# A change to a kernel

A Trainium2 kernel in raw Bass. Each change is traced through the code before it is run; then its result is given, and at the end why.

## The inputs

From the reference program:

~~~python
kernel_name = 'mk_flamingo_gated_d1_seqx_r4_b667d5'
~~~

The reference program's inputs, by name, type and shape:

~~~text
x: float32 [4, 512, 256]
ctx_1024: float32 [4, 1601, 256]
itok_BxS_0_511: int32 [4, 512]
g_xattn: float32 [1]
g_ffn: float32 [1]
L0_xattn_Wq: float32 [256, 256]
L0_xattn_Wkv: float32 [512, 256]
L0_xattn_Wo: float32 [256, 256]
L0_ffn_gate_w: float32 [8, 256]
L0_ffn_w1: float32 [8, 256, 1024]
L0_ffn_b1: float32 [8, 1024]
L0_ffn_w2: float32 [8, 1024, 256]
L0_ffn_b2: float32 [8, 256]
~~~

## The kernel

This version passes the check below. Parts that the changes do not touch are left out, as marked.

~~~python
from contextlib import ExitStack
import concourse.bass as bass
from concourse import mybir
P = 128
F32 = mybir.dt.float32
F16 = mybir.dt.float16
BF16 = mybir.dt.bfloat16
I32 = mybir.dt.int32
U8 = mybir.dt.uint8
U32 = mybir.dt.uint32
ALU = mybir.AluOpType
ACT = mybir.ActivationFunctionType
AX_X = mybir.AxisListType.X
HEADS, WIN, TOP_K = 16, 4, 2
EPS = 1e-5
MASKED = -3.0e38
X_SCALE, W_SCALE, H_SCALE = 64.0, 64.0, 4.0
W_UNSCALE = 1.0 / (H_SCALE * W_SCALE) / W_SCALE
def flamingo_layer(nc, x, ctx_in, seg, g_xattn, g_ffn, Wq, Wkv, Wo, gate_w, w1, b1, w2, b2, out):
    B, S, D = x.shape
    CTX = ctx_in.shape[1]
    E, _, F = w1.shape
    T = B * S // P
    TPB = S // P
    HD = D // HEADS
    KC = D // P
    FC = F // P
    NT = T * TOP_K + E - 1
    N_TOK = B * S
    CHUNKS = CTX // P
    UNITS = 4 * E
    UC = KC * F // 2
    assert TPB == 4 and KC == 2 and FC == 8 and T == 16 and UNITS == 2 * T and D == 256
    xd = nc.dram_tensor("tokens_split", (N_TOK + P, 2 * D), F16).ap()
    acc = nc.dram_tensor("rows_sum", (N_TOK + P, D), F32).ap()
    kvd = nc.dram_tensor("keys_values", (B * CTX, 2 * D), F32).ap()
# ... lines 37 to 46 left out
    with ExitStack() as ctx:
        def sb(name, shape, dt):
            return ctx.enter_context(nc.sbuf_tensor(name, shape, dt))
        def sem(name):
            return ctx.enter_context(nc.semaphore(name))
# ... lines 52 to 60 left out
        b1T = sb("b1T", [P, E * FC], F32)
# ... lines 62 to 73 left out
        ident16 = sb("ident16", [P, P], F16)
        before = sb("before", [P, P], F16)
# ... lines 76 to 129 left out
        def over(i, *dims, spare=spare):
            names = " ".join("abc"[:len(dims)])
            n = 1
            for d in dims:
                n *= d
            return spare[:, i:i + n].rearrange(f"p ({names}) -> p {names}", **dict(zip("abc", dims)))
# ... lines 136 to 153 left out
        r_end = sb("r_end", [P, E], F32)
# ... lines 155 to 169 left out
        slot_row = sb("slot_row", [P, NT], I32)
        slot_w = sb("slot_w", [P, NT], F32)
        l_cmp = over(0, NT, E, spare=kv_rest[0])
        l_e = flat_x2T[:, 2 * NT:3 * NT]
        tile_e = sb("tile_e", [P, NT], I32)
        gcol = sb("gcol", [P, 2, 1], I32)
        scol = sb("scol", [P, 2, 1], I32)
        sel0_16 = sel0.bitcast(F16)
        xg = [sel0_16[:, 512 * i:512 * i + 512] for i in range(2)]
        xT = [sel0_16[:, 1024 + 512 * i:1536 + 512 * i].rearrange("p (a c) -> p a c", a=4) for i in range(2)]
        y_sb = [sel0[:, 1024 + 256 * i:1280 + 256 * i] for i in range(2)]
        h32 = [sel1[:, 1024 * i:1024 * i + 1024] for i in range(2)]
        kv16 = kv_words.bitcast(F16)
        h_hi = [kv16[:, 1024 * i:1024 * i + 1024] for i in range(2)]
        h_lo = [kv16[:, 2048 + 1024 * i:3072 + 1024 * i] for i in range(2)]
        ps = ctx.enter_context(nc.psum_tensor("ps", [P, 8, 512], F32))
# ... lines 186 to 192 left out
        ps_x16 = ps[:, 0, :].bitcast(F16)
        ps_h = [ps[:, 1:3, :].rearrange("p a c -> p (a c)"), ps[:, 3:5, :].rearrange("p a c -> p (a c)")]
        ps_y = [ps[:, 5, :], ps[:, 6, :]]
# ... lines 196 to 206 left out
        block = ctx.enter_context(nc.Block())
        def wait(eng, name, value):
            if not isinstance(value, int) or value > 0:
                eng.wait_ge(s[name], value)
        def wait_apart(eng, name, value):
            wait(eng, name, value)
            if not isinstance(value, int):
                eng.sem_inc(s["unused"], 1)
        def half_count(t, parity):
            return 8 * (t - parity) + 16
        def attention_steps(eng, step, lead, lag):
            def fixed(t):
                step(t, t % 4, lambda d: 0 <= t + d < T)
            for t in range(-lead, 4):
                fixed(t)
            with eng.Fori(1, 3) as b:
                for k in range(4):
                    step(b * 4 + k, k, lambda d: True)
            for t in range(12, T + lag):
                fixed(t)
        def expert_steps(eng, step, lead, lag):
            def fixed(q):
                step(q, q % 2, lambda d: 0 <= q + d < NT)
            for q in range(-lead, 4):
                fixed(q)
            with eng.Fori(2, (NT - 4) // 2) as i:
                for k in range(2):
                    step(i * 2 + k, k, lambda d: True)
            for q in range((NT - 4) // 2 * 2, NT + lag):
                fixed(q)
        def at(v):
            return slice(v, v + 1) if isinstance(v, int) else bass.ds(v, 1)
        def tile_of(ap, v):
            return ap[:, at(v), :].rearrange("p o c -> p (o c)")
        def spread_mid(ap, n):
            return ap.rearrange("p (o c) -> p o c", o=1).to_broadcast([P, n, ap.shape[1]])
        def raw(u):
            return w_parts[:, at(u + 2), :, :].rearrange("p o a c -> p (o a c)").bitcast(F32)
        def part_of(u, a):
            return w_parts[:, at(u), a, :].rearrange("p o c -> p (o c)")
        def flag(eng):
            eng.wait_ge(s["seg_flag"], 1)
            return eng.value_load(general_i[0:1, 0:1], min_val=0, max_val=1)
        @block.sync
        def _(sp):
            sp.dma_start(segr_i[:, :], seg_tiles).then_inc(s["seg_in"], 16)
            sp.dma_start(seg_i, seg_row.to_broadcast([P, N_TOK])).then_inc(s["seg_in"], 16)
            sp.dma_start(wq_raw, Wq.rearrange("(o p) c -> p o c", p=P)).then_inc(s["wraw_in"], 16)
            sp.dma_start(wkv_raw, Wkv.rearrange("(o p) c -> p o c", p=P)).then_inc(s["wraw_in"], 16)
            sp.dma_start(wo_raw, Wo.rearrange("(o p) c -> p o c", p=P)).then_inc(s["wraw_in"], 16)
            sp.dma_start(ctx0, ctx_first).then_inc(s["ctx_in"], 16)
            sp.wait_ge(s["consts"], 6)
            sp.dma_start(xd[N_TOK:N_TOK + P, :], zeros[:, :]).then_inc(s["zero_out"], 16)
            sp.dma_start(acc[N_TOK:N_TOK + P, :], zeros.bitcast(F32)).then_inc(s["zero_out"], 16)
            def chunk(n, row):
                sp.dma_start(ctx_g, ctx_rows[bass.ds(row, P), :]).then_inc(s["g_ctx"], 16)
                sp.wait_ge(s["g_kv"], n + 1)
                sp.dma_start(kvd[bass.ds(row, P), :], kv_g).then_inc(s["g_stored"], 16)
                wait_apart(sp, "g_stored", n * 16 + 16)
            def weights_in(t, k):
                e = t // 2 if isinstance(t, int) else (t - k) // 2 + k // 2
                if k % 2 == 0:
                    src = w1_v[at(e), :, :, :].rearrange("o p k f -> p (o k) f")
                    shape = dict(k=KC)
                else:
                    src = w2_v[at(e), :, :, :].rearrange("o p c n -> p (o c) n")
                    shape = dict(k=FC)
                places = slice(2 * t + 2, 2 * t + 4) if isinstance(t, int) else bass.ds(t * 2 + 2, 2)
                dst = w_parts[:, places, :, :].rearrange("p u a c -> p (u a c)").bitcast(F32)\
                    .rearrange("p (k n) -> p k n", **shape)
                sp.dma_start(dst, src).then_inc(s[f"w_in{k}"], 16)
            for b in range(B):
                sp.wait_ge(s[f"x_in{b}"], 16)
            for t in range(4):
                weights_in(t, t)
            general = flag(sp)
            with sp.If(general > 0):
                sp.wait_ge(s["kv_done"], B)
                with sp.Fori(0, B) as b:
                    with sp.Fori(0, CHUNKS) as c:
                        chunk(b * (CHUNKS + 1) + c, b * CTX + c * P)
                    chunk(b * (CHUNKS + 1) + CHUNKS, b * CTX + (CTX - P))
            sp.wait_ge(s["seg_cast"], 1)
            def step(t, k, live):
                if live(4):
                    wait_apart(sp, f"w_in{k}", (t - k) * 4 + 16)
                    weights_in(t + 4, k)
                if live(-2):
                    wait_apart(sp, "xsplit_ok", t - 1)
                    sp.dma_start(xd_v[at(t - 2), :, :].rearrange("o p d -> p (o d)"),
                                 xsplit[:, k % 2, :]).then_inc(s[f"xd_out{k % 2}"], 16)
            attention_steps(sp, step, 0, 2)
            for b in range(B):
                sp.wait_ge(s["acc_ok"], TPB * (b + 1))
                sp.dma_start(acc_v[:, TPB * b:TPB * b + TPB, :],
                             xs[:, TPB * b:TPB * b + TPB, :]).then_inc(s["acc_out"], 16)
            sp.wait_ge(s["scattered"], 16 * NT)
            sp.dma_start(out_rows, acc[0:N_TOK, :]).then_inc(s["out_done"], 16)
            sp.wait_ge(s["out_done"], 16)
            for n in range(2):
                sp.wait_ge(s[f"xd_out{n}"], 16 * T // 2)
            sp.wait_ge(s["zero_out"], 32)
        @block.gpsimd
        def _(pool):
# ... lines 311 to 329 left out
            pool.wait_ge(s["aggr1"], T)
            pool.tensor_scalar(rstd1[:, :], mv1[:, :, 1], EPS, None, ALU.add).then_inc(s["var1"], 1)
            pool.wait_ge(s["var1"], 1)
            pool.tensor_tensor(rstd1[:, :], rstd1[:, :], half[:, :], ALU.pow).then_inc(s["rstd1_ok"], 1)
            general = flag(pool)
            def step(t, k, live):
                if live(1):
                    with pool.If(general > 0):
                        pool.wait_ge(s["g_stored"], 16 * B * (CHUNKS + 1))
                        pool.wait_ge(s["setup"], 1)
                        wait(pool, "aT_ps", t)
                        for j in range(WIN):
                            pool.tensor_copy(win_col[:, j, :], win_i[:, at(t + 1), j]).then_inc(s["g_col"], 1)
                        wait_apart(pool, "g_col", t * WIN + 2 * WIN)
                        for j in range(WIN):
                            pool.indirect_dma_start(sel[:, (k + 1) % 2, j, :], None, kvd,
                                                    bass.IndirectOffsetOnAxis(win_col[:, j, :], 0))\
                                .then_inc(s["g_rows"], 16)
                        pool.wait_ge(s["g_rows"], t * 16 * WIN + 32 * WIN)
                        for j in range(WIN):
                            pool.sem_inc(s["sel_ok"], 1)
                if live(-2):
                    pool.wait_ge(s["x2hi_ok"], t - 1)
                    n = k % 2
                    pool.tensor_tensor(xsplit[:, n, D:2 * D], x2[:, :], xsplit[:, n, 0:D], ALU.subtract)\
                        .then_inc(s["xsplit_ok"], 1)
                if live(0):
                    pool.wait_ge(s["prob_ok"], t + 1)
                    v = sel[:, k % 2, :, D:2 * D].rearrange("p j (h d) -> p j h d", d=HD)
                    pr = prob[:, k % 2, :, :].rearrange("p j (h o) -> p j h o", o=1).to_broadcast([P, WIN, HEADS, HD])
                    pool.tensor_tensor(v, v, pr, ALU.mult).then_inc(s["v_ok"], 1)
                if live(-1):
                    n = (k + 1) % 2
                    wait_apart(pool, "aggr2", t)
                    pool.tensor_scalar(var2[:, :], mv2[:, n, 1:2], EPS, X_SCALE ** -2, ALU.add, ALU.mult).then_inc(s["var2_ok"], 1)
                    pool.wait_ge(s["var2_ok"], t)
                    pool.tensor_tensor(rstd2[:, n, :], var2[:, :], half[:, 0:1], ALU.pow)\
                        .then_inc(s["rstd2_ok"], 1)
                if live(0):
                    pool.wait_ge(s["w_scaled"], t + 1)
                    pool.tensor_tensor(part_of(t * 2 + 1, 1), raw(t * 2 + 1), part_of(t * 2 + 1, 0), ALU.subtract)\
                        .then_inc(s["w_lo_ok1"], 1)
            attention_steps(pool, step, 1, 2)
            def add_b2(t):
                pool.wait_ge(s["b2_rows_ok"], t + 1)
                pool.tensor_tensor(xs[:, t, :], b2_rows[t % 4], xs[:, t, :], ALU.add).then_inc(s["acc_ok"], 1)
            for t in range(T):
                add_b2(t)
            for n in range(2):
                pool.wait_ge(s[f"xd_out{n}"], 16 * T // 2)
            pool.wait_ge(s["zero_out"], 32)
            pool.wait_ge(s["rt"], RT_LIST)
            def moe(q, k, live):
                if live(3):
                    n = (k + 1) % 2
                    wait(pool, f"gathered{n}", half_count(q + 1, n))
                    pool.tensor_copy(gcol[:, n, :], slot_row[:, at(q + 3)]).then_inc(s["gcol_ok"], 1)
                    wait(pool, "gcol_ok", q + 4)
                    wait_apart(pool, "xT_ps", q + 2)
                    pool.indirect_dma_start(xg[n], None, xd, bass.IndirectOffsetOnAxis(gcol[:, n, :], 0))\
                        .then_inc(s[f"gathered{n}"], 16)
                if live(-1):
                    n = (k + 1) % 2
                    if isinstance(q, int) and q == 1:
                        pool.wait_ge(s["acc_out"], 16 * B)
                    wait(pool, "scattered", q * 16 - 16)
                    pool.tensor_copy(scol[:, n, :], slot_row[:, at(q - 1)]).then_inc(s["scol_ok"], 1)
                    wait(pool, "scol_ok", q)
                    wait_apart(pool, "y_ok", q)
                    pool.indirect_dma_start(acc, bass.IndirectOffsetOnAxis(scol[:, n, :], 0), y_sb[n], None,
                                            compute_op=ALU.add).then_inc(s["scattered"], 16)
            expert_steps(pool, moe, 3, 1)
            pool.wait_ge(s["scattered"], 16 * NT)
        @block.scalar
        def _(act):
            act.dma_start(gates[:, 0:1], g_xattn.rearrange("(o n) -> o n", o=1).to_broadcast([P, 1]))\
# ... lines 406 to 419 left out
            act.activation(gateT[:, :, :].rearrange("p k c -> p (k c)"), ps_a[:, 0:KC * E], ACT.Copy)\
                .then_inc(s["small_T"], 1)
            act.activation(b1T[:, :], ps_a[:, 64:64 + E * FC], ACT.Copy).then_inc(s["small_T"], 1)
            for b in range(B):
                act.wait_ge(s["ctxT_ps"], b + 1)
# ... lines 425 to 434 left out
            def chunk(n):
                act.wait_ge(s["g_ctxT_ps"], n + 1)
                act.activation(ctxT_g.rearrange("p k c -> p (k c)"), ps_t[:, 0:256], ACT.Copy).then_inc(s["g_ctxT"], 1)
                act.wait_ge(s["g_kv_ps"], n + 1)
                act.activation(kv_g, ps_sel[:, 0, :], ACT.Copy).then_inc(s["g_kv"], 1)
# ... lines 440 to 442 left out
            def step(t, k, live):
                if live(1):
                    act.wait_ge(s["xnT_ps"], t + 2)
                    wait(act, "q_ps", t + 1)
                    act.activation(xnT[:, :, :].rearrange("p k c -> p (k c)"), ps_t[:, 0:256], ACT.Copy)\
                        .then_inc(s["xnT_ok"], 1)
                if live(-1):
                    act.wait_ge(s["aT_ps"], t)
                    wait(act, "o_ps", t - 1)
                    act.activation(aT[:, :, :].rearrange("p k c -> p (k c)"), ps_a[:, 0:256], ACT.Copy)\
                        .then_inc(s["aT_ok"], 1)
                if live(0):
                    act.wait_ge(s[f"w_in{k}"], (t - k) * 4 + 16)
                    wait_apart(act, "w_lo_ok0", t)
                    act.activation(part_of(t * 2, 0), raw(t * 2), ACT.Copy, scale=W_SCALE).then_inc(s["w_hi_ok0"], 1)
                if live(-2):
                    act.wait_ge(s["x2T_ps"], t - 1)
                    wait(act, "logit_ps", t - 2)
                    act.activation(x2T[:, :, :].rearrange("p k c -> p (k c)"), ps_t[:, 256:512], ACT.Copy)\
                        .then_inc(s["x2T_ok"], 1)
                if live(0):
                    act.wait_ge(s["shifted"], t + 1)
                    act.activation(prob[:, k % 2, :, :].rearrange("p j h -> p (j h)"),
                                   score[:, k % 2, :, :].rearrange("p j h -> p (j h)"), ACT.Exp,
                                   scale=float(HD) ** -0.5).then_inc(s["exped"], 1)
                if live(1):
                    with act.If(general < 1):
                        wait(act, "aT_ps", t)
                        for j in range(WIN):
                            act.wait_ge(s["sel_ps"], t * WIN + (WIN + j + 1))
                            act.activation(sel[:, (k + 1) % 2, j, :], ps_sel[:, j, :], ACT.Copy)\
                                .then_inc(s["sel_ok"], 1)
                if live(-2):
                    act.wait_ge(s["logit_ps"], t - 1)
                    act.activation(tile_of(logit, t - 2), ps_a[:, 256:256 + E], ACT.Copy, scale=1.0 / X_SCALE)\
                        .then_inc(s["logit_ok"], 1)
                if live(0):
                    act.wait_ge(s[f"w_in{k}"], (t - k) * 4 + 16)
                    wait_apart(act, "w_lo_ok1", t)
                    act.activation(part_of(t * 2 + 1, 0), raw(t * 2 + 1), ACT.Copy, scale=W_SCALE)\
                        .then_inc(s["w_hi_ok1"], 1)
                    wait_apart(act, "w_hi_ok1", t + 1)
                    act.activation(raw(t * 2 + 1), raw(t * 2 + 1), ACT.Copy, scale=W_SCALE)\
                        .then_inc(s["w_scaled"], 1)
            attention_steps(act, step, 1, 2)
            act.wait_ge(s["rt"], RT_SHIFT)
            act.activation(r_ex[:, :, :], r_tmp[:, :, :], ACT.Exp).then_inc(s["rt_exp"], 1)
            act.activation(var2[:, :], half[:, 0:1], ACT.Silu).then_inc(s["unused"], 1)
            for g in range(4):
                act.wait_ge(s["combT_ps"], g + 1)
# ... lines 493 to 497 left out
                act.activation(b2_rows[t % 4], b2_bank[t % 4][:, 0:D], ACT.Copy).then_inc(s["b2_rows_ok"], 1)
            def moe(q, k, live):
                if live(0):
                    e = act.value_load(tile_e[0:1, at(q)], min_val=0, max_val=E - 1)
                    biases = b1T[:, bass.ds(e * FC, FC)]
                    wait(act, "hlo_ok", q * 2 - 2)
                    for c in range(FC):
                        if c % 4 == 0:
                            act.wait_ge(s["h_ps"], q * 2 + (c // 4 + 1))
                        act.activation(h32[k][:, c * P:c * P + P], ps_h[k][:, c * P:c * P + P], ACT.Silu,
                                       bias=biases[:, c:c + 1], scale=1.0 / (X_SCALE * W_SCALE))\
                            .then_inc(s["silu_ok"], 1)
            act.wait_ge(s["rt"], RT_LIST)
            expert_steps(act, moe, 0, 0)
        @block.tensor
        def _(pe):
            pe.wait_ge(s["consts"], 8)
# ... lines 515 to 524 left out
            for c in range(KC):
                pe.transpose(ps_a[:, c * E:c * E + E], gate_raw[:, c * P:c * P + P], ident[0:E, 0:E])
            pe.transpose(ps_a[:, 64:64 + E * FC], b1_raw[:, :], ident[0:E * FC, 0:E * FC]).then_inc(s["ps_small"], 1)
            pe.wait_ge(s["seg_f"], 1)
            pe.wait_ge(s["wT"], 4)
# ... lines 530 to 544 left out
            def chunk(n):
                pe.wait_ge(s["g_ctx"], n * 16 + 16)
                for c in range(KC):
                    mm = pe.transpose(ps_t[:, P * c:P * c + P], ctx_g[:, c * P:c * P + P], ident[:, :])
                mm.then_inc(s["g_ctxT_ps"], 1)
                pe.wait_ge(s["g_ctxT"], n + 1)
                for c in range(KC):
                    mm = pe.matmul(ps_sel[:, 0, :], ctxT_g[:, c, :], WkvT[:, c, :], start=(c == 0), stop=(c == KC - 1))
                mm.then_inc(s["g_kv_ps"], 1)
# ... lines 554 to 557 left out
            def step(t, k, live):
                if live(1):
                    pe.wait_ge(s["xn_ok"], t + 2)
                    wait(pe, "xnT_ok", t + 1)
                    for c in range(KC):
                        mm = pe.transpose(ps_t[:, c * P:c * P + P], xn[:, c * P:c * P + P], ident[:, :])
                    mm.then_inc(s["xnT_ps"], 1)
                if live(-1):
                    pe.wait_ge(s["v_ok"], t)
                    wait(pe, "aT_ok", t - 1)
                    wait(pe, "logit_ok", t - 2)
                    for c in range(KC):
                        for j in range(WIN):
                            mm = pe.matmul(ps_a[:, c * P:c * P + P], sel[:, (k + 1) % 2, j, D + c * P:D + c * P + P],
                                           ident[:, :], start=(j == 0), stop=(j == WIN - 1))
                    mm.then_inc(s["aT_ps"], 1)
                if live(-2):
                    if live(1):
                        pe.wait_ge(s["xnT_ok"], t + 2)
                    pe.wait_ge(s["x2_ok"], t - 1)
                    for c in range(KC):
                        mm = pe.transpose(ps_t[:, 256 + c * P:256 + c * P + P], x2[:, c * P:c * P + P], ident[:, :])
                    mm.then_inc(s["x2T_ps"], 1)
                if live(-1):
                    pe.wait_ge(s["aT_ok"], t)
                    wait(pe, "x1_ok", t - 1)
                    for c in range(KC):
                        mm = pe.matmul(ps_o[:, 0:D], aT[:, c, :], WoT[:, c, :], start=(c == 0), stop=(c == KC - 1))
                    mm.then_inc(s["o_ps"], 1)
                if live(1):
                    with pe.If(general < 1):
                        pe.wait_ge(s["hot_ok"], t + 2)
                        for j in range(WIN):
                            wait(pe, "sel_ok", t * WIN + (j + 1))
                            for m in range(3):
                                if isinstance(t, int):
                                    rows = kv3[:, m, (t + 1) // TPB, :]
                                else:
                                    rows = kv3[:, m, bass.ds(pe_batch[0] + (1 if k == 3 else 0), 1), :]\
                                        .rearrange("p o c -> p (o c)")
                                mm = pe.matmul(ps_sel[:, j, :], onehot[:, (k + 1) % 2, j, :], rows,
                                               start=(m == 0), stop=(m == 2))
                            mm.then_inc(s["sel_ps"], 1)
                if live(-2):
                    pe.wait_ge(s["x2T_ok"], t - 1)
                    if live(-1):
                        pe.wait_ge(s["aT_ok"], t)
                    for c in range(KC):
                        mm = pe.matmul(ps_a[:, 256:256 + E], x2T[:, c, :], gateT[:, c, :],
                                       start=(c == 0), stop=(c == KC - 1))
                    mm.then_inc(s["logit_ps"], 1)
                if live(1):
                    pe.wait_ge(s["xnT_ok"], t + 2)
                    wait(pe, "kprod", t + 1)
                    for c in range(KC):
                        mm = pe.matmul(ps_q[:, 0:D], xnT[:, c, :], WqT[:, c, :], start=(c == 0), stop=(c == KC - 1))
                    mm.then_inc(s["q_ps"], 1)
            pe_batch = [None]
            def attention_pe():
                def fixed(t):
                    step(t, t % 4, lambda d: 0 <= t + d < T)
                for t in range(-1, 4):
                    fixed(t)
                with pe.Fori(1, 3) as b:
                    pe_batch[0] = b
                    for k in range(4):
                        step(b * 4 + k, k, lambda d: True)
                for t in range(12, T + 2):
                    fixed(t)
            attention_pe()
            pe.wait_ge(s["rt"], RT_PAIRS)
            m16 = r_m16[:, :, :].rearrange("p t e -> p (t e)")
            pe.matmul(ps_q[:, 0:P], before[:, :], m16, start=True, stop=True)
            pe.matmul(ps_q[:, P:2 * P], ones16[:, :], m16, start=True, stop=True).then_inc(s["rt_ps"], 1)
            pe.wait_ge(s["rt"], RT_COMB)
            for t in range(T):
                mm = pe.transpose(ps_sel[0:E, t // 4, (t % 4) * P:(t % 4) * P + P], r_comb[:, t, :], ident[:, :])
                if t % 4 == 3:
                    mm.then_inc(s["combT_ps"], 1)
            def b2_part(t):
                if t < 4:
                    pe.wait_ge(s["combT_ok"], 4)
                wait(pe, "b2_rows_ok", t - 3)
                pe.matmul(b2_bank[t % 4][:, 0:D], r_combT[:, t, :], b2_sb[:, :], start=True, stop=True)\
                    .then_inc(s["b2_ps"], 1)
            for t in range(T):
                b2_part(t)
            for n in range(2 * T):
                if n % T == 0:
                    pe.wait_ge(s["rt"], RT_HOT + n // T)
                mm = pe.matmul(ps_o[:, 0:3 * NT], row_hot[:, n, :],
                               col_val[:, n, :, :].rearrange("p i q -> p (i q)"),
                               start=(n == 0), stop=(n == 2 * T - 1))
            mm.then_inc(s["list_ps"], 1)
            pe.wait_ge(s["w_lo_ok0"], T)
            pe.wait_ge(s["w_lo_ok1"], T)
            pe.wait_ge(s["b2_rows_ok"], T)
            expert_of = [pe.alloc_register(f"expert_{n}") for n in range(2)]
            expert_before = [pe.alloc_register(f"expert_before_{n}") for n in range(2)]
            w_bytes = w_parts[:, :, :, :].rearrange("p u a c -> p (u a c)").bitcast(U8)
            def expert_byte(register):
                return pe.snap(pe.snap(register, min_val=0, max_val=E - 1) * (4 * 2 * UC * 2))
            def weights_at(first, unit, part, column, n):
                return w_bytes[:, bass.ds(first + (((unit * 2 + part) * UC + column) * 2), n * 2)].bitcast(F16)
            def moe(q, k, live):
                n = (k + 1) % 2
                if live(1):
                    if isinstance(q, int) and q == -1:
                        pe.reg_load(expert_of[n], tile_e[0:1, q + 1:q + 2])
                    up_first = expert_byte(expert_of[n])
                    pe.wait_ge(s["xT_ok"], q + 2)
                    wait(pe, "silu_ok", q * FC)
                if live(-1):
                    down_first = expert_byte(expert_before[n])
                    wait(pe, "y_ok", q - 2)
                for c in range(FC):
                    if live(1):
                        products = []
                        for kc in range(KC):
                            hi = weights_at(up_first, kc, 0, c * P, P)
                            lo = weights_at(up_first, kc, 1, c * P, P)
                            products += [(hi, xT[n][:, kc, :]), (hi, xT[n][:, KC + kc, :]), (lo, xT[n][:, kc, :])]
                        for i, (w, xx) in enumerate(products):
                            mm = pe.matmul(ps_h[n][:, c * P:c * P + P], w, xx, start=(i == 0),
                                           stop=(i == len(products) - 1))
                        if c % 4 == 3:
                            mm.then_inc(s["h_ps"], 1)
                    if live(-1):
                        if c % 4 == 0:
                            pe.wait_ge(s["hlo_ok"], q * 2 + (c // 4 - 1))
                        rhi = weights_at(down_first, KC + c // 4, 0, c % 4 * D, D)
                        rlo = weights_at(down_first, KC + c // 4, 1, c % 4 * D, D)
                        hi, lo = h_hi[n][:, c * P:c * P + P], h_lo[n][:, c * P:c * P + P]
                        pe.matmul(ps_y[n][:, 0:D], hi, rhi, start=(c == 0), stop=False)
                        pe.matmul(ps_y[n][:, 0:D], hi, rlo, start=False, stop=False)
                        mm = pe.matmul(ps_y[n][:, 0:D], lo, rhi, start=False, stop=(c == FC - 1))
                        if c == FC - 1:
                            mm.then_inc(s["y_ps"], 1)
                    if live(2) and c == FC // 2:
                        wait(pe, f"gathered{k}", half_count(q + 2, k))
                        wait(pe, "xT_ok", q + 2)
                        for h in range(4):
                            mm = pe.transpose(ps_x16[:, h * P:h * P + P], xg[k][:, h * P:h * P + P], ident16[:, :])
                        mm.then_inc(s["xT_ps"], 1)
                if k == 1:
                    for m in range(2):
                        if live(m):
                            pe.reg_mov(expert_before[(k + m) % 2], expert_of[(k + m) % 2])
                    if live(3):
                        both = slice(q + 2, q + 4) if isinstance(q, int) else bass.ds(q + 2, 2)
                        pe.reg_load([expert_of[1], expert_of[0]], tile_e[0:1, both])
            expert_steps(pe, moe, 2, 1)
        @block.vector
        def _(dve):
            v = nc.vector
            dve.wait_ge(s["consts"], 13)
            v.tensor_copy(ident16[:, :], ident[:, :]).then_inc(s["cast_consts"], 1)
            v.tensor_copy(iota[:, :], iota_i[:, :]).then_inc(s["cast_consts"], 1)
            v.tensor_copy(part[:, :], part_i[:, :]).then_inc(s["cast_consts"], 1)
            v.tensor_copy(tok16[:, :], tok_i[:, :]).then_inc(s["cast_consts"], 1)
            v.tensor_copy(iota16[:, :], iota_i[:, :]).then_inc(s["cast_consts"], 1)
            dve.wait_ge(s["cast_consts"], 5)
            v.tensor_scalar(pad_row[:, :], part[:, 0:1], float(N_TOK + 1), None, ALU.add).then_inc(s["cast_consts"], 1)
            dve.wait_ge(s["seg_in"], 32)
            v.tensor_copy(segr[:, :], segr_i[:, :]).then_inc(s["seg_f"], 1)
            v.tensor_scalar(seg16[:, :], seg_i, 2047.0, -8.0, ALU.min, ALU.max).then_inc(s["seg_cast"], 1)
            dve.wait_ge(s["seg_cast"], 1)
            v.tensor_reduce(seg_max[:, :], seg16[:, :], AX_X, ALU.max).then_inc(s["seg_cast"], 1)
            dve.wait_ge(s["seg_cast"], 2)
            v.tensor_scalar(general_i[:, :], seg_max[:, :], float(P), None, ALU.is_ge).then_inc(s["seg_flag"], 1)
            for b in range(B):
                dve.wait_ge(s[f"x_in{b}"], 16)
# ... lines 730 to 737 left out
            for j in range(WIN):
                v.tensor_scalar(mask[:, :, j], segt[:, :], float(j), MASKED, ALU.is_lt, ALU.mult)
                v.tensor_scalar(win_f[:, :, j], segt[:, :], float(-j), 0.0, ALU.add, ALU.max).then_inc(s["seg_cast"], 1)
            dve.wait_ge(s["seg_cast"], 3 + WIN)
            for b in range(B):
# ... lines 743 to 833 left out
            def link(ins):
                done[0] += 1
                ins.then_inc(s["rt"], 1)
                dve.wait_ge(s["rt"], done[0])
            def by_expert(ap):
                return ap.rearrange("p (t o) -> p t o", o=1).to_broadcast([P, T, E])
# ... lines 840 to 899 left out
            def over_tiles(value, n):
                return value.rearrange("p (n o) -> p n o", o=1).to_broadcast([P, value.shape[1], n])
# ... lines 902 to 914 left out
                dve.wait_ge(s[f"xd_out{n}"], 16 * T // 2)
            link(v.tensor_tensor(l_cmp[:, :, :], spread_mid(r_end[:, :], NT), tiles, ALU.is_le))
            link(v.tensor_reduce(l_e[:, :], l_cmp[:, :, :], AX_X, ALU.add))
            link(v.tensor_scalar(tile_e[:, :], l_e[:, :], float(E - 1), None, ALU.min))
            dve.wait_ge(s["list_ps"], 1)
            link(v.tensor_scalar(l_empty[:, :], ps_o[:, 0:NT], 0.5, pad_row[:, 0:1], ALU.is_lt, ALU.mult))
            link(v.tensor_scalar(l_idx[:, :], ps_o[:, 0:NT], -1.0, None, ALU.add))
            v.tensor_scalar(l_w[:, :], ps_o[:, 2 * NT:3 * NT], W_UNSCALE, None, ALU.mult)
            link(v.tensor_tensor(slot_row[:, :], l_idx[:, :], l_empty[:, :], ALU.add))
            link(v.scalar_tensor_tensor(out=slot_w[:, :], in0=ps_o[:, NT:2 * NT], scalar=W_UNSCALE,
                                        in1=l_w[:, :], op0=ALU.mult, op1=ALU.add))
            assert done[0] == RT_LIST
            def moe(q, k, live):
                if live(0):
                    for h in range(2):
                        cols = slice(512 * h, 512 * h + 512)
                        dve.wait_ge(s["silu_ok"], q * FC + 4 * (h + 1))
                        wait(dve, "y_ps", q - 1)
                        v.tensor_scalar(h_hi[k][:, cols], h32[k][:, cols], H_SCALE, None, ALU.mult)\
                            .then_inc(s["hhi_ok"], 1)
                        dve.wait_ge(s["hhi_ok"], q * 2 + (h + 1))
                        v.scalar_tensor_tensor(out=h_lo[k][:, cols], in0=h32[k][:, cols], scalar=H_SCALE,
                                               in1=h_hi[k][:, cols], op0=ALU.mult, op1=ALU.subtract)\
                            .then_inc(s["hlo_ok"], 1)
                if live(2):
                    dve.wait_ge(s["xT_ps"], q + 3)
                    wait(dve, "h_ps", q * 2 + 2)
                    v.tensor_copy(xT[k].rearrange("p a c -> p (a c)"), ps_x16[:, 0:512]).then_inc(s["xT_ok"], 1)
                if live(-1):
                    n = (k + 1) % 2
                    dve.wait_ge(s["y_ps"], q)
                    wait(dve, "scattered", q * 16 - 32)
                    v.tensor_scalar(y_sb[n], ps_y[n][:, 0:D], slot_w[:, at(q - 1)], None, ALU.mult)\
                        .then_inc(s["y_ok"], 1)
            expert_steps(dve, moe, 2, 1)
RT_SHIFT, RT_PAIRS, RT_COMB, RT_HOT, RT_LIST = 2, 10, 13, 37, 45
_INS = ["x", "ctx_1024", "itok_BxS_0_511", "g_xattn", "g_ffn", "L0_xattn_Wq", "L0_xattn_Wkv", "L0_xattn_Wo",
        "L0_ffn_gate_w", "L0_ffn_w1", "L0_ffn_b1", "L0_ffn_w2", "L0_ffn_b2"]
def kernel(**inputs):
# ... lines 954 to 959 left out
    for name in _INS:
        a = _np.ascontiguousarray(inputs[name])
        arrays[f"in_{name}"] = a
        args.append(nc.dram_tensor(f"in_{name}", a.shape, _mybir.dt.from_np(a.dtype), kind="ExternalInput").ap())
    shape = inputs["x"].shape
    args.append(nc.dram_tensor("out_0", shape, _mybir.dt.float32, kind="ExternalOutput").ap())
# ... lines 966 to 969 left out
~~~

## The check

Each version is built for the chip and then run in the instruction-level simulator with its race detector on. The run must end, and the outputs must be finite and agree with the reference within bounds. A version can fail by a data race, a semaphore race, a deadlock, NaN or inf, wrong values, a read of memory that it has not written, or a refusal by the build. The simulator fills memory that was never written with NaN and refuses most reads of bytes that still belong to an earlier tile. The race detector takes semaphore waits and drains, with what follows from them, as order. Queue order serves between TensorE's matmuls and transposes, except in the row-tile case below; on another engine it does not order a compute instruction's write after an earlier compute instruction's read, whatever the distance. It also counts as data races, when nothing orders them, two engines on one PSUM bank and 32-partition quadrant, reads included; two matmuls from different row tiles of one tiling mode into one bank and quadrant; and two Pool instructions in which different Q7 cores both read or both write the same 16 partitions, the cores being counted from each operand's start partition. A wait on an engine's compute instruction covers its earlier compute instructions. Most reads of SBUF or PSUM bytes last written under another tensor's name are refused, padding included.

## Change 1, to the kernel above

~~~diff
--- before.py
+++ after.py
@@ -1,4 +1,4 @@
-from contextlib import ExitStack
+from contextlib import ExitStack, nullcontext
 import concourse.bass as bass
 from concourse import mybir
 P = 128
@@ -26,6 +26,8 @@
     KC = D // P
     FC = F // P
     NT = T * TOP_K + E - 1
+    FULL = T * TOP_K
+    LAST_LOOPED = (FULL - 3) // 4 * 4
     N_TOK = B * S
     CHUNKS = CTX // P
     UNITS = 4 * E
@@ -172,6 +174,7 @@
         l_cmp = over(0, NT, E, spare=kv_rest[0])
         l_e = flat_x2T[:, 2 * NT:3 * NT]
         tile_e = sb("tile_e", [P, NT], I32)
+        tiles_i = sb("tiles_i", [P, 1], I32)
         gcol = sb("gcol", [P, 2, 1], I32)
         scol = sb("scol", [P, 2, 1], I32)
         sel0_16 = sel0.bitcast(F16)
@@ -226,14 +229,18 @@
                 fixed(t)
         def expert_steps(eng, step, lead, lag):
             def fixed(q):
-                step(q, q % 2, lambda d: 0 <= q + d < NT)
+                step(q, q % 4, lambda d: 0 <= q + d < NT)
             for q in range(-lead, 4):
                 fixed(q)
-            with eng.Fori(2, (NT - 4) // 2) as i:
-                for k in range(2):
-                    step(i * 2 + k, k, lambda d: True)
-            for q in range((NT - 4) // 2 * 2, NT + lag):
+            with eng.Fori(1, LAST_LOOPED // 4) as i:
+                for k in range(4):
+                    step(i * 4 + k, k, lambda d: True)
+            for q in range(LAST_LOOPED, NT + lag):
                 fixed(q)
+        def tile_count(eng):
+            return eng.value_load(tiles_i[0:1, 0:1], min_val=FULL, max_val=NT)
+        def filled(eng, tiles, q):
+            return eng.If(tiles > q) if isinstance(q, int) and q >= FULL else nullcontext()
         def at(v):
             return slice(v, v + 1) if isinstance(v, int) else bass.ds(v, 1)
         def tile_of(ap, v):
@@ -296,11 +303,13 @@
                     sp.dma_start(xd_v[at(t - 2), :, :].rearrange("o p d -> p (o d)"),
                                  xsplit[:, k % 2, :]).then_inc(s[f"xd_out{k % 2}"], 16)
             attention_steps(sp, step, 0, 2)
+            sp.wait_ge(s["rt"], RT_LIST)
             for b in range(B):
                 sp.wait_ge(s["acc_ok"], TPB * (b + 1))
                 sp.dma_start(acc_v[:, TPB * b:TPB * b + TPB, :],
                              xs[:, TPB * b:TPB * b + TPB, :]).then_inc(s["acc_out"], 16)
-            sp.wait_ge(s["scattered"], 16 * NT)
+            tiles = tile_count(sp)
+            wait_apart(sp, "scattered", tiles * 16)
             sp.dma_start(out_rows, acc[0:N_TOK, :]).then_inc(s["out_done"], 16)
             sp.wait_ge(s["out_done"], 16)
             for n in range(2):
@@ -379,27 +388,30 @@
                 pool.wait_ge(s[f"xd_out{n}"], 16 * T // 2)
             pool.wait_ge(s["zero_out"], 32)
             pool.wait_ge(s["rt"], RT_LIST)
+            tiles = tile_count(pool)
             def moe(q, k, live):
                 if live(3):
                     n = (k + 1) % 2
-                    wait(pool, f"gathered{n}", half_count(q + 1, n))
-                    pool.tensor_copy(gcol[:, n, :], slot_row[:, at(q + 3)]).then_inc(s["gcol_ok"], 1)
-                    wait(pool, "gcol_ok", q + 4)
-                    wait_apart(pool, "xT_ps", q + 2)
-                    pool.indirect_dma_start(xg[n], None, xd, bass.IndirectOffsetOnAxis(gcol[:, n, :], 0))\
-                        .then_inc(s[f"gathered{n}"], 16)
+                    with filled(pool, tiles, q + 3):
+                        wait(pool, f"gathered{n}", half_count(q + 1, n))
+                        pool.tensor_copy(gcol[:, n, :], slot_row[:, at(q + 3)]).then_inc(s["gcol_ok"], 1)
+                        wait(pool, "gcol_ok", q + 4)
+                        wait_apart(pool, "xT_ps", q + 2)
+                        pool.indirect_dma_start(xg[n], None, xd, bass.IndirectOffsetOnAxis(gcol[:, n, :], 0))\
+                            .then_inc(s[f"gathered{n}"], 16)
                 if live(-1):
                     n = (k + 1) % 2
                     if isinstance(q, int) and q == 1:
                         pool.wait_ge(s["acc_out"], 16 * B)
-                    wait(pool, "scattered", q * 16 - 16)
-                    pool.tensor_copy(scol[:, n, :], slot_row[:, at(q - 1)]).then_inc(s["scol_ok"], 1)
-                    wait(pool, "scol_ok", q)
-                    wait_apart(pool, "y_ok", q)
-                    pool.indirect_dma_start(acc, bass.IndirectOffsetOnAxis(scol[:, n, :], 0), y_sb[n], None,
-                                            compute_op=ALU.add).then_inc(s["scattered"], 16)
+                    with filled(pool, tiles, q - 1):
+                        wait(pool, "scattered", q * 16 - 16)
+                        pool.tensor_copy(scol[:, n, :], slot_row[:, at(q - 1)]).then_inc(s["scol_ok"], 1)
+                        wait(pool, "scol_ok", q)
+                        wait_apart(pool, "y_ok", q)
+                        pool.indirect_dma_start(acc, bass.IndirectOffsetOnAxis(scol[:, n, :], 0), y_sb[n], None,
+                                                compute_op=ALU.add).then_inc(s["scattered"], 16)
             expert_steps(pool, moe, 3, 1)
-            pool.wait_ge(s["scattered"], 16 * NT)
+            wait_apart(pool, "scattered", tiles * 16)
         @block.scalar
         def _(act):
             act.dma_start(gates[:, 0:1], g_xattn.rearrange("(o n) -> o n", o=1).to_broadcast([P, 1]))\
@@ -498,16 +510,19 @@
                 act.activation(b2_rows[t % 4], b2_bank[t % 4][:, 0:D], ACT.Copy).then_inc(s["b2_rows_ok"], 1)
             def moe(q, k, live):
                 if live(0):
-                    e = act.value_load(tile_e[0:1, at(q)], min_val=0, max_val=E - 1)
-                    biases = b1T[:, bass.ds(e * FC, FC)]
-                    wait(act, "hlo_ok", q * 2 - 2)
-                    for c in range(FC):
-                        if c % 4 == 0:
-                            act.wait_ge(s["h_ps"], q * 2 + (c // 4 + 1))
-                        act.activation(h32[k][:, c * P:c * P + P], ps_h[k][:, c * P:c * P + P], ACT.Silu,
-                                       bias=biases[:, c:c + 1], scale=1.0 / (X_SCALE * W_SCALE))\
-                            .then_inc(s["silu_ok"], 1)
+                    n = k % 2
+                    with filled(act, tiles, q):
+                        e = act.value_load(tile_e[0:1, at(q)], min_val=0, max_val=E - 1)
+                        biases = b1T[:, bass.ds(e * FC, FC)]
+                        wait(act, "hlo_ok", q * 2 - 2)
+                        for c in range(FC):
+                            if c % 4 == 0:
+                                act.wait_ge(s["h_ps"], q * 2 + (c // 4 + 1))
+                            act.activation(h32[n][:, c * P:c * P + P], ps_h[n][:, c * P:c * P + P], ACT.Silu,
+                                           bias=biases[:, c:c + 1], scale=1.0 / (X_SCALE * W_SCALE))\
+                                .then_inc(s["silu_ok"], 1)
             act.wait_ge(s["rt"], RT_LIST)
+            tiles = tile_count(act)
             expert_steps(act, moe, 0, 0)
         @block.tensor
         def _(pe):
@@ -652,60 +667,87 @@
             pe.wait_ge(s["w_lo_ok0"], T)
             pe.wait_ge(s["w_lo_ok1"], T)
             pe.wait_ge(s["b2_rows_ok"], T)
-            expert_of = [pe.alloc_register(f"expert_{n}") for n in range(2)]
-            expert_before = [pe.alloc_register(f"expert_before_{n}") for n in range(2)]
+            tiles = tile_count(pe)
+            expert_of = [pe.alloc_register(f"expert_{n}") for n in range(4)]
+            expert_before = {n: pe.alloc_register(f"expert_before_{n}") for n in (3, 0)}
             w_bytes = w_parts[:, :, :, :].rearrange("p u a c -> p (u a c)").bitcast(U8)
             def expert_byte(register):
                 return pe.snap(pe.snap(register, min_val=0, max_val=E - 1) * (4 * 2 * UC * 2))
             def weights_at(first, unit, part, column, n):
                 return w_bytes[:, bass.ds(first + (((unit * 2 + part) * UC + column) * 2), n * 2)].bitcast(F16)
+            def up_chunk(q, n, c, first):
+                products = []
+                for kc in range(KC):
+                    hi = weights_at(first, kc, 0, c * P, P)
+                    lo = weights_at(first, kc, 1, c * P, P)
+                    products += [(hi, xT[n][:, kc, :]), (hi, xT[n][:, KC + kc, :]), (lo, xT[n][:, kc, :])]
+                for i, (w, xx) in enumerate(products):
+                    mm = pe.matmul(ps_h[n][:, c * P:c * P + P], w, xx, start=(i == 0), stop=(i == len(products) - 1))
+                if c % 4 == 3:
+                    mm.then_inc(s["h_ps"], 1)
+            def up_start(q):
+                wait(pe, "xT_ok", q + 1)
+                wait_apart(pe, "silu_ok", (q - 1) * FC)
+            def down_chunk(q, n, c, first):
+                if c % 4 == 0:
+                    pe.wait_ge(s["hlo_ok"], q * 2 + (c // 4 + 1))
+                rhi = weights_at(first, KC + c // 4, 0, c % 4 * D, D)
+                rlo = weights_at(first, KC + c // 4, 1, c % 4 * D, D)
+                hi, lo = h_hi[n][:, c * P:c * P + P], h_lo[n][:, c * P:c * P + P]
+                pe.matmul(ps_y[n][:, 0:D], hi, rhi, start=(c == 0), stop=False)
+                pe.matmul(ps_y[n][:, 0:D], hi, rlo, start=False, stop=False)
+                mm = pe.matmul(ps_y[n][:, 0:D], lo, rhi, start=False, stop=(c == FC - 1))
+                if c == FC - 1:
+                    mm.then_inc(s["y_ps"], 1)
+            def turn(q, n):
+                wait(pe, f"gathered{n}", half_count(q, n))
+                wait(pe, "xT_ok", q)
+                for h in range(4):
+                    mm = pe.transpose(ps_x16[:, h * P:h * P + P], xg[n][:, h * P:h * P + P], ident16[:, :])
+                mm.then_inc(s["xT_ps"], 1)
             def moe(q, k, live):
                 n = (k + 1) % 2
-                if live(1):
-                    if isinstance(q, int) and q == -1:
-                        pe.reg_load(expert_of[n], tile_e[0:1, q + 1:q + 2])
-                    up_first = expert_byte(expert_of[n])
-                    pe.wait_ge(s["xT_ok"], q + 2)
-                    wait(pe, "silu_ok", q * FC)
-                if live(-1):
-                    down_first = expert_byte(expert_before[n])
-                    wait(pe, "y_ok", q - 2)
-                for c in range(FC):
+                up, down = expert_of[(k + 1) % 4], expert_before.get((k - 1) % 4, expert_of[(k - 1) % 4])
+                if isinstance(q, int) and q == -1:
+                    pe.reg_load(up, tile_e[0:1, 0:1])
+                if isinstance(q, int) and q + 1 >= FULL:
                     if live(1):
-                        products = []
-                        for kc in range(KC):
-                            hi = weights_at(up_first, kc, 0, c * P, P)
-                            lo = weights_at(up_first, kc, 1, c * P, P)
-                            products += [(hi, xT[n][:, kc, :]), (hi, xT[n][:, KC + kc, :]), (lo, xT[n][:, kc, :])]
-                        for i, (w, xx) in enumerate(products):
-                            mm = pe.matmul(ps_h[n][:, c * P:c * P + P], w, xx, start=(i == 0),
-                                           stop=(i == len(products) - 1))
-                        if c % 4 == 3:
-                            mm.then_inc(s["h_ps"], 1)
+                        with filled(pe, tiles, q + 1):
+                            first = expert_byte(up)
+                            up_start(q + 1)
+                            for c in range(FC):
+                                up_chunk(q + 1, n, c, first)
+                    if live(2):
+                        with filled(pe, tiles, q + 2):
+                            turn(q + 2, n ^ 1)
+                    with filled(pe, tiles, q - 1):
+                        first = expert_byte(down)
+                        wait(pe, "y_ok", q - 2)
+                        for c in range(FC):
+                            down_chunk(q - 1, n, c, first)
+                else:
+                    if live(1):
+                        up_first = expert_byte(up)
+                        up_start(q + 1)
                     if live(-1):
-                        if c % 4 == 0:
-                            pe.wait_ge(s["hlo_ok"], q * 2 + (c // 4 - 1))
-                        rhi = weights_at(down_first, KC + c // 4, 0, c % 4 * D, D)
-                        rlo = weights_at(down_first, KC + c // 4, 1, c % 4 * D, D)
-                        hi, lo = h_hi[n][:, c * P:c * P + P], h_lo[n][:, c * P:c * P + P]
-                        pe.matmul(ps_y[n][:, 0:D], hi, rhi, start=(c == 0), stop=False)
-                        pe.matmul(ps_y[n][:, 0:D], hi, rlo, start=False, stop=False)
-                        mm = pe.matmul(ps_y[n][:, 0:D], lo, rhi, start=False, stop=(c == FC - 1))
-                        if c == FC - 1:
-                            mm.then_inc(s["y_ps"], 1)
-                    if live(2) and c == FC // 2:
-                        wait(pe, f"gathered{k}", half_count(q + 2, k))
-                        wait(pe, "xT_ok", q + 2)
-                        for h in range(4):
-                            mm = pe.transpose(ps_x16[:, h * P:h * P + P], xg[k][:, h * P:h * P + P], ident16[:, :])
-                        mm.then_inc(s["xT_ps"], 1)
-                if k == 1:
+                        down_first = expert_byte(down)
+                        wait(pe, "y_ok", q - 2)
+                    for c in range(FC):
+                        if live(1):
+                            up_chunk(q + 1, n, c, up_first)
+                        if live(-1):
+                            down_chunk(q - 1, n, c, down_first)
+                        if live(2) and c == FC // 2:
+                            with filled(pe, tiles, q + 2):
+                                turn(q + 2, n ^ 1)
+                if k == 3:
                     for m in range(2):
                         if live(m):
-                            pe.reg_mov(expert_before[(k + m) % 2], expert_of[(k + m) % 2])
-                    if live(3):
-                        both = slice(q + 2, q + 4) if isinstance(q, int) else bass.ds(q + 2, 2)
-                        pe.reg_load([expert_of[1], expert_of[0]], tile_e[0:1, both])
+                            pe.reg_mov(expert_before[(k + m) % 4], expert_of[(k + m) % 4])
+                    if live(2):
+                        count = min(4, NT - 2 - q) if isinstance(q, int) else 4
+                        some = slice(q + 2, q + 2 + count) if isinstance(q, int) else bass.ds(q + 2, count)
+                        pe.reg_load([expert_of[(1 + m) % 4] for m in range(count)], tile_e[0:1, some])
             expert_steps(pe, moe, 2, 1)
         @block.vector
         def _(dve):
@@ -915,6 +957,7 @@
                 dve.wait_ge(s[f"xd_out{n}"], 16 * T // 2)
             link(v.tensor_tensor(l_cmp[:, :, :], spread_mid(r_end[:, :], NT), tiles, ALU.is_le))
             link(v.tensor_reduce(l_e[:, :], l_cmp[:, :, :], AX_X, ALU.add))
+            v.tensor_copy(tiles_i[:, :], r_end[:, E - 1:E])
             link(v.tensor_scalar(tile_e[:, :], l_e[:, :], float(E - 1), None, ALU.min))
             dve.wait_ge(s["list_ps"], 1)
             link(v.tensor_scalar(l_empty[:, :], ps_o[:, 0:NT], 0.5, pad_row[:, 0:1], ALU.is_lt, ALU.mult))
@@ -924,28 +967,32 @@
             link(v.scalar_tensor_tensor(out=slot_w[:, :], in0=ps_o[:, NT:2 * NT], scalar=W_UNSCALE,
                                         in1=l_w[:, :], op0=ALU.mult, op1=ALU.add))
             assert done[0] == RT_LIST
+            tiles = tile_count(dve)
             def moe(q, k, live):
-                if live(0):
-                    for h in range(2):
-                        cols = slice(512 * h, 512 * h + 512)
-                        dve.wait_ge(s["silu_ok"], q * FC + 4 * (h + 1))
-                        wait(dve, "y_ps", q - 1)
-                        v.tensor_scalar(h_hi[k][:, cols], h32[k][:, cols], H_SCALE, None, ALU.mult)\
-                            .then_inc(s["hhi_ok"], 1)
-                        dve.wait_ge(s["hhi_ok"], q * 2 + (h + 1))
-                        v.scalar_tensor_tensor(out=h_lo[k][:, cols], in0=h32[k][:, cols], scalar=H_SCALE,
-                                               in1=h_hi[k][:, cols], op0=ALU.mult, op1=ALU.subtract)\
-                            .then_inc(s["hlo_ok"], 1)
+                n, m = k % 2, (k + 1) % 2
+                if live(0):
+                    with filled(dve, tiles, q):
+                        for h in range(2):
+                            cols = slice(512 * h, 512 * h + 512)
+                            dve.wait_ge(s["silu_ok"], q * FC + 4 * (h + 1))
+                            wait(dve, "y_ps", q - 1)
+                            v.tensor_scalar(h_hi[n][:, cols], h32[n][:, cols], H_SCALE, None, ALU.mult)\
+                                .then_inc(s["hhi_ok"], 1)
+                            dve.wait_ge(s["hhi_ok"], q * 2 + (h + 1))
+                            v.scalar_tensor_tensor(out=h_lo[n][:, cols], in0=h32[n][:, cols], scalar=H_SCALE,
+                                                   in1=h_hi[n][:, cols], op0=ALU.mult, op1=ALU.subtract)\
+                                .then_inc(s["hlo_ok"], 1)
                 if live(2):
-                    dve.wait_ge(s["xT_ps"], q + 3)
-                    wait(dve, "h_ps", q * 2 + 2)
-                    v.tensor_copy(xT[k].rearrange("p a c -> p (a c)"), ps_x16[:, 0:512]).then_inc(s["xT_ok"], 1)
+                    with filled(dve, tiles, q + 2):
+                        dve.wait_ge(s["xT_ps"], q + 3)
+                        wait(dve, "h_ps", q * 2 + 2)
+                        v.tensor_copy(xT[n].rearrange("p a c -> p (a c)"), ps_x16[:, 0:512]).then_inc(s["xT_ok"], 1)
                 if live(-1):
-                    n = (k + 1) % 2
-                    dve.wait_ge(s["y_ps"], q)
-                    wait(dve, "scattered", q * 16 - 32)
-                    v.tensor_scalar(y_sb[n], ps_y[n][:, 0:D], slot_w[:, at(q - 1)], None, ALU.mult)\
-                        .then_inc(s["y_ok"], 1)
+                    with filled(dve, tiles, q - 1):
+                        dve.wait_ge(s["y_ps"], q)
+                        wait(dve, "scattered", q * 16 - 32)
+                        v.tensor_scalar(y_sb[m], ps_y[m][:, 0:D], slot_w[:, at(q - 1)], None, ALU.mult)\
+                            .then_inc(s["y_ok"], 1)
             expert_steps(dve, moe, 2, 1)
 RT_SHIFT, RT_PAIRS, RT_COMB, RT_HOT, RT_LIST = 2, 10, 13, 37, 45
 _INS = ["x", "ctx_1024", "itok_BxS_0_511", "g_xattn", "g_ffn", "L0_xattn_Wq", "L0_xattn_Wkv", "L0_xattn_Wo",
~~~

### Trace

1. The diff, hunk by hunk.
   - Import of `nullcontext`.
   - Constants `FULL` and `LAST_LOOPED`.
   - New SBUF tensor `tiles_i` [P,1] I32.
   - `expert_steps` is unrolled by 4 instead of 2. New helpers are `tile_count` (a register load of `tiles_i`) and `filled` (an If from tile FULL on).
   - sync: a new wait on `rt`, a count load, and a final `scattered` wait of `tiles * 16`.
   - gpsimd: count load; gather and scatter under `filled`; final wait on `tiles * 16`.
   - scalar: count load; Silu under `filled`; `h32`, `ps_h` indexed by `n = k % 2`.
   - tensor: count load, four `expert_of` registers, two `expert_before`, and a tail order of up, turn, down.
   - vector: `tensor_copy(tiles_i, r_end[:, E-1:E])`, count load, and steps under `filled`.

2. Constants. `UNITS == 2 * T` with T = 16 gives E = 8, so NT = 39, FULL = 32 and LAST_LOOPED = 29 // 4 * 4 = 28. `Fori(1, 7)` covers q = 4..27, and fixed steps cover the lead to 3 and 28 to 39. Inside the loop the furthest tile is q+3 = 30, below FULL, so no If is needed for a register q. The trip count closes.

3. Parity and gather counts. Pool at q = -3 has k = 1, n = 0, tile 0. At q = -1, k = 3, n = 0, tile 2 waits `half_count(0, 0)` = 16, which is tile 0's gather. PE's `turn(33, 1)` waits 8*32+16 = 272, the 17 odd tiles 1..33. Both agree.

4. Do the four expert registers name the right tile? At q = -1, k = 3, `expert_of[0]` is loaded for tile 0 and moved to `expert_before[0]`, then tiles 1..4 go into registers 1, 2, 3, 0.
   q = 1 takes down tile 0 from `expert_before[0]`; q = 2 takes tile 1 from register 1; q = 3 takes tile 2 from register 2. The moves then keep tiles 3 and 4, used at q = 4 and 5.
   In the loop, q = 27 loads tiles 29..32. At q = 31 tiles 33..36 follow, and at q = 35 `min(4, 39-2-35)` = 2 gives tiles 37 and 38. All indices lie inside NT.

5. Does the tail order deadlock? At q = 31 PE does up(32), turn(33), down(30).
   up(32) needs `xT_ok` 33, given by the vector step 30, and `silu_ok` 248, which is tiles 0..30. Vector step 30 needs turn(32) and `h_ps` 62, both issued by PE by q = 30.
   turn(33) needs tile 33's gather, issued at pool q = 30 with `xT_ps` >= 32. down(30) needs `hlo_ok` 62 from vector step 30.
   The chain always points to an earlier step, so there is no cycle.

6. If only 32 tiles are filled, PE at q = 31 skips up(32) and turn(33) and runs down(30). q = 32 runs down(31), as 31 < FULL gives `nullcontext`. Every engine tests the same count against the same tile number. The last scatter, tile 31, brings `scattered` to 512 = 32 * 16, which both final waits ask for.

7. The sync wait `sp.wait_ge(s["rt"], RT_LIST)` now precedes the `acc_out` stores. Of the printed lines, only pool at q = 1 waits on `acc_out`, after its own `RT_LIST` wait. Nothing printed ahead of RT_LIST needs those stores, so this closes. Parts of the vector code are left out.

8. Who writes `tiles_i`, and what orders each read? The writer is `v.tensor_copy(tiles_i[:, :], r_end[:, E - 1:E])`, with no increment of its own.
   Seven links remain from `l_cmp` to `slot_w`. With `assert done[0] == RT_LIST` = 45, they bring `rt` to 39 (`l_cmp`), 40 (`l_e`), 41 (`tile_e`), and so on to 45. The copy sits between 40 and 41, so a wait for at least 41 covers it.

9. Readers one at a time.
   - sync waits RT_LIST = 45 before `tile_count(sp)`: covered.
   - gpsimd has `pool.wait_ge(s["rt"], RT_LIST)` just before: covered.
   - scalar has `act.wait_ge(s["rt"], RT_LIST)` just before: covered.
   - vector loads after the link that waits for 45: covered.
   - tensor: the lines before `tiles = tile_count(pe)` are the waits for `w_lo_ok0`, `w_lo_ok1` and `b2_rows_ok`. Before those stands `pe.wait_ge(s["rt"], RT_HOT + n // T)`, at most 37 + 1 = 38.

10. Does one of those other waits carry the order to PE? `w_lo_ok1` comes from pool in the attention steps. `b2_rows_ok` comes from scalar's copies, before scalar's RT_LIST wait. `w_lo_ok0` counts T weight splits; its producer is not printed, but scalar's attention steps wait on it before the routing.
    `tile_count` itself holds no wait, unlike `flag`, which waits on `seg_flag`. The `list_ps` increment runs from PE to vector, and vector waits on it only after the copy. So nothing printed orders the write of `tiles_i` with PE's load.

11. Why was the old PE load of `tile_e` safe? It stood at q = -1, after `turn(0)` at q = -2 had waited on `gathered0`. That gather is issued by pool behind its RT_LIST wait, so the order came transitively. The new load stands ahead of `expert_steps` and gains nothing from it.

12. Which access comes first? After `rt` 38 vector still does an `xd_out` wait, the compare, the reduce and then the copy. PE issues 16 more matmuls, and its register load need not wait for them: the Trainium skill's PSUM page says a sequencer waits only for dispatch of earlier instructions, not completion. Either access can come first. Should the load win, it reads bytes never written; in both cases the pair is unordered.

13. Weighing. The register rotation, counts and tail order hold. The fault is the tensor engine's load of `tiles_i` with `rt` known only to be 38, against a vector write after `rt` 40. No semaphore orders that pair on any schedule, so a data race is the expected first report; a read of unwritten memory is the second possibility, depending on timing.

Verdict before the run: it fails with a data race (chance of passing: 4 in 100).

### Result

The version read memory that it had not written, or went out of bounds.

~~~text
RuntimeError: Attempt to read data for sbuf tensor tiles_i (id: 74) accessed memory that's uninitialized
~~~

## Trying a fix

Step 9 found it: the tensor engine reaches `tile_count(pe)` knowing `rt` only to 38, while `tiles_i` is written between counts 40 and 41. The message names that tensor, unwritten. The repair must order this load too; the other four loads already follow 45.

~~~diff
--- before.py
+++ after.py
@@ -668,4 +668,5 @@
             pe.wait_ge(s["w_lo_ok1"], T)
             pe.wait_ge(s["b2_rows_ok"], T)
+            pe.wait_ge(s["rt"], RT_LIST)
             tiles = tile_count(pe)
             expert_of = [pe.alloc_register(f"expert_{n}") for n in range(4)]
~~~

The count of 45 comes after the copy into `tiles_i`, and also after `tile_e`, so both register loads see written data. The vector engine needs `list_ps` to reach 45, but the tensor engine issues that increment before the new wait, so no cycle forms. Left-out vector lines could still ask for something later, which is unlikely. The remaining risk is a fault in the conditional tail that the first message hid; its counts agreed when traced. Chance of passing: 91 in 100.

The patched version passed the check.

The run confirms that ordering the tensor engine's load clears the message and that no other fault stops this check; the patched version was not run on a chip. The patch cures the fault. A count of 41 would cover the copy, but 45 adds no order for the transposes and matmuls that follow: the next PE work, `turn(0)`, waits for a gather that pool issues behind `RT_LIST`. The printed lines show no other load to mend. The `filled` hunks were not tested alone.

## Why change 1 failed

A register load of bytes that another engine wrote needs a wait of its own engine that covers the write, directly or through a chain; another engine's wait serves it only if the loading engine then waits on something ordered after that wait. The old `tile_e` load got that order through `gathered0`; the new load of `tiles_i` stands ahead of `expert_steps` and does not get it.

A chip could go wrong too. The Trainium skill's architecture page says engines synchronize only through semaphores; PE could branch in `filled` on a garbage count.

The trace in hindsight. Steps 8 to 11 found the real pair; step 13 ranked the outcome wrongly. It took "a data race is the expected first report" and put the unwritten read second. Step 12 had already set out what each side still had to do, then left "Either access can come first" without following that to the report.

The printed code pointed to the load. `tiles_i` is a new tensor with a single write, so a load that runs early can only meet unwritten bytes, and the simulator refuses that at the read. After `rt` 38, PE's waits before the load are only on attention and bias work, and none of them needs the vector work between `rt` 38 and the copy. The `rt` counts and the register rotation recount correctly, and the patched version passed with one wait more.

To carry over. When a change adds a register load of a tensor written once, find for each loading engine what its waits cover, with what follows from them through other engines, and check that this includes the write. If it does not and the reader has less work left than the writer, an uninitialized read is the likelier first report than a race.
